# A change to a kernel

A Trainium2 kernel in raw Bass. Each change is traced through the code before it is run; then its result is given, and at the end why.

## The inputs

The reference program's inputs, by name, type and shape:

~~~text
L0_attn_x: float32 [16, 256, 128]
L0_attn_Wq: float32 [4096, 128]
L0_attn_bq: float32 [4096]
L0_attn_Wk: float32 [512, 128]
L0_attn_bk: float32 [512]
L0_attn_Wv: float32 [512, 128]
L0_attn_bv: float32 [512]
L0_attn_Wo: float32 [128, 4096]
L0_attn_bo: float32 [128]
L0_attn_sinks: float32 [64]
L0_ffn_gate_kernel: float32 [128, 16]
L0_ffn_gate_bias: float32 [16]
L0_ffn_w_gate: float32 [16, 128, 64]
L0_ffn_w_up: float32 [16, 128, 64]
L0_ffn_w_down: float32 [16, 64, 128]
L0_ffn_sw_gate: float32 [128, 128]
L0_ffn_sw_up: float32 [128, 128]
L0_ffn_sw_down: float32 [128, 128]
L0_c: float32 [16, 128]
L0_wmod: float32 [128, 768]
L1_attn_wq_lat: float32 [128, 32]
L1_attn_wk_lat: float32 [128, 32]
L1_attn_wv_lat: float32 [128, 32]
L1_attn_wq_heads: float32 [32, 128]
L1_attn_wk_heads: float32 [32, 128]
L1_attn_wv_heads: float32 [32, 128]
L1_attn_w_proj: float32 [128, 128]
L1_attn_b_proj: float32 [128]
L1_ffn_phi_w: float32 [2048, 128]
L1_ffn_phi_b: float32 [2048]
L1_ffn_expert_w: float32 [64, 128, 128]
L1_ffn_expert_b: float32 [64, 128]
L1_c: float32 [16, 128]
L1_wmod: float32 [128, 768]
L2_attn_miu_x: float32 [1, 1, 128]
L2_attn_lambda_: float32 [5, 1, 1, 128]
L2_attn_A_lora: float32 [128, 160]
L2_attn_B_lora: float32 [5, 32, 128]
L2_attn_td_miu: float32 [1, 1, 128]
L2_attn_td_A: float32 [128, 64]
L2_attn_td_B: float32 [64, 128]
L2_attn_u: float32 [2, 64]
L2_attn_Wr: float32 [128, 128]
L2_attn_Wk: float32 [128, 128]
L2_attn_Wv: float32 [128, 128]
L2_attn_Wg: float32 [128, 128]
L2_attn_Wo: float32 [128, 128]
L2_attn_gn_gamma: float32 [128]
L2_attn_gn_beta: float32 [128]
L2_ffn_Wg: float32 [16, 128]
L2_ffn_W1: float32 [16, 128, 128]
L2_ffn_b1: float32 [16, 128]
L2_ffn_W2: float32 [16, 128, 128]
L2_ffn_b2: float32 [16, 128]
L2_ffn_W3: float32 [16, 128, 128]
L2_ffn_b3: float32 [16, 128]
L2_c: float32 [16, 128]
L2_wmod: float32 [128, 768]
L3_attn_Wq: float32 [128, 128]
L3_attn_bq: float32 [128]
L3_attn_Wk: float32 [128, 128]
L3_attn_bk: float32 [128]
L3_attn_Wv: float32 [128, 128]
L3_attn_bv: float32 [128]
L3_attn_Wo: float32 [128, 128]
L3_attn_bo: float32 [128]
L3_ffn_Wg: float32 [8, 128]
L3_ffn_W1: float32 [8, 256, 128]
L3_ffn_W2: float32 [8, 128, 256]
L3_ffn_W3: float32 [8, 256, 128]
L3_c: float32 [16, 128]
L3_wmod: float32 [128, 768]
~~~

## The kernel

This version passes the check below. Parts that the changes do not touch are left out, as marked.

~~~python
from contextlib import ExitStack
import numpy as np
import concourse.bass as bass
from concourse import mybir
F32 = mybir.dt.float32
I32 = mybir.dt.int32
U32 = mybir.dt.uint32
BF16 = mybir.dt.bfloat16
F32R = mybir.dt.float32r
ALU = mybir.AluOpType
ACT = mybir.ActivationFunctionType
AX = mybir.AxisListType.X
P = 128
NB = 16
NT = 32
PHASES = (0, 7)
NEG = -1e30
TW = 11028
CONST = [("ident", 128), ("mwin", 256), ("mcaus", 256), ("ones", 128), ("tri", 128),
# ... lines 20 to 27 left out
SM = [("wlat", 96), ("wq96", 512), ("wk96", 512), ("wv96", 128), ("wproj", 512), ("bproj", 1),
# ... lines 29 to 41 left out
        self.sem, self.n = sem, 0
# ... lines 43 to 51 left out
        self.sem, self.base = sem, base
    def __call__(self, v):
        return self.sem, self.base + v
def past(e, sig, v):
    if v > 0:
        e.wait_ge(sig.sem, sig.base + v)
def done(inst, sig, when=True):
    if when:
        inst.then_inc(sig.sem, 1)
class Region:
    def __init__(self, ap, width_):
        self.ap, self.w, self.at = ap, width_, 0
# ... lines 64 to 68 left out
    def many(self, n, w):
        return [self.get(w) for _ in range(n)]
def views(tile, spec, at=0):
# ... lines 72 to 78 left out
def sems(k, kind, **totals):
    out = {}
    for n, total in totals.items():
        key = f"{kind}_{n}"
        if key not in k.counted:
            k.counted[key] = [k.ctx.enter_context(k.nc.semaphore(key)), 0]
        sem, base = k.counted[key]
        out[n] = Sig(sem, base)
        k.counted[key][1] = base + total
    return out
def again(k, kind, **names):
    return {n: sems(k, kind, **{old: total})[old] for n, (old, total) in names.items()}
def setup(nc, ctx, dram, out):
# ... lines 92 to 94 left out
    sem = lambda n: ctx.enter_context(nc.semaphore(n))
    one = lambda n: Sig(sem(n), 0)
# ... lines 97 to 108 left out
    k.C_tile = sb("C", width(CONST))
    k.C = views(k.C_tile, CONST)
# ... lines 111 to 122 left out
    k.bank = [ctx.enter_context(nc.psum_tensor(f"ps{i}", [P, 512], F32)) for i in range(8)]
# ... lines 124 to 127 left out
def transpose(k, e, out, in_):
    return e.transpose(out, in_, k.C["ident"])
# ... lines 130 to 141 left out
    r.at = width(MODS)
# ... lines 143 to 181 left out
    c.then(e.scalar_tensor_tensor(out=b, in0=g, scalar=-1.0, in1=g, op0=ALU.mult, op1=ALU.max))
# ... lines 183 to 186 left out
def gate_rows_plan(k, l, no):
    g = K()
    g.l, g.no = l, no
    g.col = k.modT[:, 96 * l + 80:96 * l + 96]
    return g
def gate_rows_pe(k, g, e, hs, banks, js=range(4)):
    for h in hs:
        past(e, k.s_rows, 4 * g.no + h - 1)
        for j in js:
            b = 4 * h + j
            done(e.matmul(banks[h % 2][:, 128 * j:128 * j + 128], g.col[:, b:b + 1].broadcast_to([P, 128]),
                          k.C["ident"], start=True, stop=True), k.s_row, j == 3)
# ... lines 199 to 210 left out
    region.at = n0
# ... lines 212 to 248 left out
def group_root_dve(k, n, e, B, part):
    c, at = k.cd, slice(4 * B, 4 * B + 4)
    v, y, t = n.v1[:, at], n.rstd[:, at], n.v2
    if part == 0:
# ... lines 253 to 277 left out
    for b in (2 * B, 2 * B + 1):
        e.activation(k.HT[:, b * 256:(b + 1) * 256], bank[:, (b % 2) * 256:(b % 2) * 256 + 256], ACT.Identity,
                     scale=k.modT[:, n.s_c + 16 + b:n.s_c + 17 + b],
                     bias=k.modT[:, n.s_c + b:n.s_c + b + 1]).then_inc(k.s_h.sem, 1)
def attention_plan(k, l, no, w, t_w):
    a = K()
    a.l, a.w, a.t_w, a.no = l, w, t_w, no
    a.nG, a.HG, a.d, a.CH = 8, 8, 64, 4
    a.scale = a.d ** -0.5
    a.groups, a.units = NB * a.nG, 2 * NB * a.nG
    R, G, W = Region(k.T, TW), Region(k.gbbc, 2048), Region(k.W3, width(SM))
    a.qT, a.kT = R.many(2, 1024), R.many(2, 512)
    a.nv = 3
    a.va = G.many(a.nv, 256)
    a.bk = R.get(a.nG // 2)
# ... lines 293 to 299 stand in the diff
    a.nsink = R.get(64)
    b_ = k.bank
    a.Sb, a.side, a.acc = b_[0:3], b_[6], b_[7]
    a.Ob = b_[3], b_[5]
    a.Tb = (b_[4], b_[3]), (b_[5], b_[4])
    a.uses = {}
# ... lines 306 to 312 stand in the diff
def attention_ahead(a, n):
    out = [("q0", n + 1)] if n + 1 < a.groups else []
    out += [attention_side(a, n)] if attention_side(a, n) else []
    return out + ([("q1", n + 1)] if n + 1 < a.groups else [])
def attention_side(a, n):
    step, of = ("v", n + 1) if n % 2 else ("k", n + 2)
    return (step, of) if of < a.groups else None
def attention_rounds(a):
    for n in range(a.groups + 2):
        group = lambda lag: n - lag if 0 <= n - lag < a.groups else None
        ahead = n + 1 if n + 1 < a.groups else None
        yield group(0), group(1), group(2), ahead, attention_side(a, n)
def attention_pe(k, a, e):
    s, w = a.s, a.w
    h0 = 16 * a.no
# ... lines 328 to 340 left out
                              w["wv"][:, 64 * g:64 * g + 128], start=True, stop=True), s["side"], j == 1)
        else:
            j = int(step[1])
            for c in range(2):
                done(e.matmul(a.side[:, 256 * c:256 * c + 256],
                              w["wq"][:, 512 * g + 128 * (2 * j + c):512 * g + 128 * (2 * j + c) + 128], x,
                              start=True, stop=True), s["side"], c == 1)
    def scores(i):
        n, s4 = divmod(i, 2)
        q, kt = a.qT[n % 2], a.kT[n // 2 % 2]
        e.wait_ge(*s["free"](taken(f"q{s4}", n)))
        e.wait_ge(*s["keys"](n // 2 + 1))
        past(e, s["masked"], 3 * i)
        for p, qt, j, last in ((0, 0, 0, 0), (1, 1, 0, 0), (0, 0, 1, 0), (1, 1, 1, 1), (0, 1, 0, 0), (1, 0, 0, 0),
                               (0, 1, 1, 1), (1, 0, 1, 1)):
# ... lines 356 to 369 stand in the diff
            if c == 0 and i % 2 == 0:
                past(e, s["even"], i)
            elif c == 0 or i % 2 == 0:
                past(e, s["o"], i - 1)
            else:
                e.wait_ge(*s["odd"](2 * i))
            for h in range(4):
                at = 512 * c + 128 * h
                done(transpose(k, e, a.Tb[i % 2][c][:, 128 * h:128 * h + 128], a.Pr[i % 4][:, at:at + 128]), s["turn"],
                     h == 3)
    def out(n):
        b, g = divmod(n, a.nG)
        past(e, s["x"], b)
        e.wait_ge(*s["o"](2 * n + 2))
        for c in range(a.CH):
            done(e.matmul(a.acc[:, 0:256], w["wo"][:, (g * a.CH + c) * 128:(g * a.CH + c + 1) * 128],
                          a.oT[n % 2][:, 256 * c:256 * c + 256], start=(g == 0 and c == 0),
                          stop=(g == a.nG - 1 and c == a.CH - 1)), s["out"], c == a.CH - 1)
    def values(i):
        v, pt, bank = a.va[i // 4 % a.nv], a.PT[i % 2], a.Ob[i % 2]
        g0 = 64 * (i // 2 % 2)
        e.wait_ge(*s["odd"](2 * i + 2))
        e.wait_ge(*s["even"](i + 1))
        for c in range(3):
# ... lines 394 to 401 stand in the diff
    for n, turning, leaving, ahead, kv in attention_rounds(a):
        if n is not None:
            scores(2 * n)
        if leaving is not None:
            values(2 * leaving)
            values(2 * leaving + 1)
        if n is not None:
            scores(2 * n + 1)
        if turning is not None:
            turn(2 * turning)
        if ahead is not None:
            project("q0", ahead)
        if leaving is not None:
            out(leaving)
        if kv is not None:
            project(*kv)
        if turning is not None:
            turn(2 * turning + 1)
        if ahead is not None:
            project("q1", ahead)
        if leaving is not None and leaving % a.nG == a.nG - 1:
            e.wait_ge(*s["y"](leaving // a.nG + 1))
            for j in range(2):
                done(transpose(k, e, a.acc[:, 128 * j:128 * j + 128], a.yT[:, 128 * j:128 * j + 128]), s["yread"], j == 1)
def attention_dve(k, a, e):
    s, w, c_ = a.s, a.w, k.cd
    e.wait_ge(*k.s_h(16 * a.no + 16))
    e.wait_ge(*a.t_w)
    c_.then(e.tensor_scalar(a.nsink, w["sink"], -1.0, None, ALU.mult))
    e.scalar_tensor_tensor(out=a.isold, in0=k.C["ident"], scalar=-NEG, in1=k.C["mwin"][:, 0:128], op0=ALU.mult,
                           op1=ALU.add).then_inc(s["part"].sem, 1)
    e.tensor_tensor(a.isnew, k.C["ident"], k.C["tri"], ALU.add).then_inc(s["part"].sem, 1)
    for r in range(2):
        rows = slice(64 * r, 64 * r + 64)
# ... lines 436 to 447 stand in the diff
                                     w["bq"][:, 4 * g + 2 + c:4 * g + 3 + c], None, ALU.add), s["free"], c == 1)
        elif step == "k":
            kt = a.kT[n // 2 % 2]
            e.tensor_scalar(kt[:, 0:256], a.side[:, 0:256], a.bk[:, g // 2:g // 2 + 1], None,
                            ALU.add).then_inc(s["free"].sem, 1)
        else:
            m = n // 2
            past(e, s["values"], 4 * (m + 1 - a.nv))
            bv = w["bv"][:, 64 * g:64 * g + 128].unsqueeze(1).broadcast_to([P, 2, 128])
            e.tensor_tensor(a.va[m % a.nv].rearrange("p (t w) -> p t w", t=2),
                            a.side[:, 0:256].rearrange("p (t w) -> p t w", t=2), bv, ALU.add).then_inc(s["free"].sem, 1)
# ... lines 459 to 472 stand in the diff
            done(e.tensor_tensor_reduce(sm[:, at:at + 128], src, m, 1.0, -3.0e38, ALU.add, ALU.max, mx[:, col:col + 1]),
                 s["masked"], x == (3 if bank == 2 else 1))
    both = lambda ap: ap.rearrange("p (t h) -> p t h", t=2)
    def parted(t):
        bank = a.Tb[t % 2][0]
        e.wait_ge(*s["turn"](2 * t + 1))
        past(e, s["values"], t - 1)
        for j, is_ in enumerate((a.isold, a.isnew)):
            e.copy_predicated(a.PT[t % 2][:, 512 * j:512 * j + 512].rearrange("p (h w) -> p h w", h=4),
                              is_.unsqueeze(1).broadcast_to([P, 4, 128]).bitcast(I32),
                              bank.rearrange("p (h w) -> p h w", h=4)).then_inc(s["odd"].sem, 1)
    def shift(i):
        ng = a.ngs[i % 4]
        q0 = 8 * (i // 2 % a.nG) + 4 * (i % 2)
        over = lambda ap: ap[:, q0:q0 + 4].unsqueeze(1).broadcast_to([P, 2, 4])
        e.wait_ge(*s["masked"](3 * i + 3))
        past(e, s["exps"], i - 3)
        e.scalar_tensor_tensor(out=both(ng), in0=both(a.mxs[i % 4]), scalar=-a.scale, in1=over(a.nsink), op0=ALU.mult,
                               op1=ALU.min).then_inc(s["shift"].sem, 1)
    def inverse(d):
        den, rin = a.dens[d % 4], a.rins[d % 4]
        e.wait_ge(*s["summed"](d + 1))
        past(e, s["norm"], 2 * (d - 3))
        e.reciprocal(rin, den).then_inc(s["inv"].sem, 1)
    def masks(i):
        past(e, s["exps"], i - 1)
        past(e, s["shift"], i - 3)
# ... lines 500 to 504 left out
    e.memset(a.Sb[2][:, :], 0.0).then_inc(s["part"].sem, 1)
    project("k", 0)
    project("v", 0)
    for n, turning, leaving, ahead, kv in attention_rounds(a):
        if n is not None:
            project("q1", n)
            masks(2 * n)
            shift(2 * n)
# ... lines 513 to 518 left out
        if n is not None:
            shift(2 * n + 1)
        if kv is not None:
            project(*kv)
        last = leaving is not None and leaving % a.nG == a.nG - 1
        b = leaving // a.nG if last else 0
        if last:
# ... lines 526 to 529 left out
        if turning is not None:
            parted(2 * turning + 1)
        if n is not None:
            inverse(2 * n)
        if last:
            x = k.X[:, 256 * b:256 * b + 256]
            e.wait_ge(*s["yread"](b + 1))
            e.tensor_tensor(x, x, a.acc[:, 0:256], ALU.add).then_inc(s["x"].sem, 1)
            e.wait_ge(*s["x"](b + 1))
            stats(k, e, 2 * b)
            stats(k, e, 2 * b + 1)
def attention_act(k, a, e):
    s, w = a.s, a.w
    e.wait_ge(*k.s_h(16 * a.no + 16))
    e.wait_ge(*a.t_w)
# ... lines 545 to 551 stand in the diff
    def weights(i, first, last):
        for x in range(first, last):
            c = 4 + x if x < 4 else x - 4
            at, w_ = 128 * x, 128
            done(e.activation(a.Pr[i % 4][:, at:at + w_], a.Sm[i % 2][:, at:at + w_], ACT.Exp,
                              bias=a.ngs[i % 4][:, c:c + 1], scale=a.scale,
                              accum_out=a.dens[i % 4][:, c:c + 1]), s["exps"], x == 7)
    def turned(i):
        e.wait_ge(*s["turn"](2 * i + 2))
        past(e, s["values"], i - 1)
        e.activation(a.PT[i % 2][:, 1024:1536], a.Tb[i % 2][1][:, :], ACT.Copy, bias=0.0, scale=1.0).then_inc(s["even"].sem, 1)
    def outputs(v):
        m, s4 = divmod(v, 2)
        e.wait_ge(*s["values"](v + 1))
        past(e, s["out"], m - 1)
# ... lines 567 to 569 left out
    def begin(x):
        e.wait_ge(*s["shift"](x + 1))
        past(e, s["turn"], 2 * (x - 3))
        past(e, s["inv"], x - 3)
    def sinks(x):
        e.wait_ge(*s["sshift"](x + 1))
        e.activation(a.ess[x % 4], a.tks[x % 4], ACT.Exp, bias=0.0, scale=1.0).then_inc(s["sexp"].sem, 1)
# ... lines 577 to 589 left out
            weights(2 * n, 3, 6)
        if turning is not None:
            turned(2 * turning)
        if ahead is not None:
            project(ahead)
        if n is not None:
            weights(2 * n, 6, 8)
            sinks(2 * n)
            begin(2 * n + 1)
            weights(2 * n + 1, 0, 2)
        if turning is not None:
            turned(2 * turning + 1)
def attention_pool(k, a, e):
    s, c_ = a.s, k.cq
    e.wait_ge(*k.s_h(16 * a.no + 16))
# ... lines 605 to 610 stand in the diff
        past(e, s["norm"], 4 * n - 6)
        c_.then(e.tensor_copy(kt[0:64, 256:512], kt[64:128, 0:256]))
        c_.hold(e)
        e.tensor_copy(kt[64:128, 256:512], kt[0:64, 0:256]).then_inc(s["keys"].sem, 1)
        e.wait_ge(*s["keys"](n // 2 + 1))
    def sinks(i):
        ng, tk = a.ngs[i % 4], a.tks[i % 4]
        q0 = 8 * (i // 2 % a.nG) + 4 * (i % 2)
        e.wait_ge(*s["shift"](i + 1))
        past(e, s["sexp"], i - 3)
        e.tensor_tensor(tk.rearrange("p (t h) -> p t h", t=2), ng.rearrange("p (t h) -> p t h", t=2),
                        a.w["sink"][:, q0:q0 + 4].unsqueeze(1).broadcast_to([P, 2, 4]), ALU.add).then_inc(s["sshift"].sem, 1)
    both(0)
    sinks(0)
    for i in range(a.units):
# ... lines 626 to 628 left out
        e.wait_ge(*s["exps"](i + 1))
        e.wait_ge(*s["sexp"](i + 1))
        e.tensor_tensor(den, den, a.ess[i % 4], ALU.add).then_inc(s["summed"].sem, 1)
        e.wait_ge(*s["inv"](i + 1))
        for at, c in ((0, 4), (512, 0)):
            pr = a.Pr[i % 4][:, at:at + 512].rearrange("p (h t) -> p h t", h=4)
            e.tensor_tensor(pr, pr, a.rins[i % 4][:, c:c + 4].unsqueeze(2).broadcast_to([P, 4, 128]),
                            ALU.mult).then_inc(s["norm"].sem, 1)
        if i % 4 == 0 and i // 2 + 2 < a.groups:
            both(i // 2 + 2)
PARTS = ("q0", "k0", "q1", "k1")
AHEAD_UNITS = 9
def heads_plan(k, l, no, causal, w, t_w, norm):
    a = K()
    a.l, a.no, a.causal, a.w, a.t_w, a.norm = l, no, causal, w, t_w, norm
# ... lines 644 to 647 left out
    R, G = Region(k.T, TW), Region(k.gbbc, 2048)
# ... lines 649 to 656 left out
    a.lats, a.oN, a.oc, a.yT = G.many(2, 256), G.many(2, 256), G.many(2, 256), G.many(2, 256)
# ... lines 658 to 661 left out
    for step in a.steps:
        if step[0] not in ("far", "near0", "near1", "mb", "norm", "stats"):
            a.uses[step] = len(a.uses)
    n = len(a.uses)
    a.s = sems(k, "h", side=n, free0=(n + 1) // 2, free1=n // 2, far=4 * a.slots, near=4 * a.slots, max=4 * a.slots,
# ... lines 667 to 672 left out
def heads_steps(a):
    misc = {0: (("q0", 8), ("k0", 8), ("stats", -12)), 1: (("out", -9), ("nat0", -5), ("nat1", -5)),
            2: (("mt", 2), ("q1", 6), ("k1", 6)), 3: (("v", 1), ("back", -7), ("x", -11), ("lat", 9))}
    yield "wo", 0
    for s in range(-9, a.slots + 9):
# ... lines 678 to 685 left out
        if 0 <= s < ROOTS + 2:
            yield "norm", s
        if s == ROOTS + 2:
            yield "ht", 7
        for i, (step, ahead) in enumerate(misc[s % 4]):
# ... lines 691 to 710 left out
def heads_pe(k, a, e, steps):
    s, w = a.s, a.w
    e.wait_ge(*a.t_w)
    for step, n in steps:
        if step in ("mb", "stats", "norm"):
            pass
        elif step == "ht":
            group_turn_pe(k, a.norm, e, n, heads_room(a, e, step, n))
# ... lines 719 to 740 left out
        elif step in ("near0", "near1"):
# ... lines 742 to 744 left out
            for qt in range(2):
                for p in range(2):
                    r = slice(32 * (2 * h + p), 32 * (2 * h + p) + 32)
                    if qt == 0:
                        past(e, s["max"], 4 * n + 2 * h + p - 1)
                    at, width_ = qt * a.w1, 256 if qt else a.w1
                    o = a.near[p][:, at:at + width_]
                    done(e.matmul(o, q[r, to + 128 * qt:to + 128 * qt + 128], kk[r, to:to + width_],
                                  start=True, stop=True), s["near"], qt == 1)
# ... lines 754 to 768 left out
        elif step in ("lat", "q0", "q1", "k0", "k1", "v"):
# ... lines 770 to 789 left out
        elif step == "mt":
            o = heads_room(a, e, step, n)
            e.wait_ge(*s["mb"](n + 1))
            for qt in range(2):
                done(transpose(k, e, o[:, 128 * qt:128 * qt + 128], a.mb[n % 2][:, 128 * qt:128 * qt + 128]), s["side"],
                     qt == 1)
        elif step in ("nat0", "nat1"):
            qt = int(step[3])
            o = heads_room(a, e, step, n)
            for c in range(4):
                e.wait_ge(*heads_taken(a, "pv", 4 * n + c))
                done(transpose(k, e, o[:, 128 * c:128 * c + 128],
                               a.oT[n % 2][:, 256 * c + 128 * qt:256 * c + 128 * qt + 128]), s["side"], c == 3)
        elif step == "back":
            o = heads_room(a, e, step, n)
            for qt in range(2):
                e.wait_ge(*heads_taken(a, f"nat{qt}", n))
                done(transpose(k, e, o[:, 128 * qt:128 * qt + 128], a.oN[n % 2][:, 128 * qt:128 * qt + 128]), s["side"],
                     qt == 1)
# ... lines 809 to 827 left out
def heads_enter_dve(k, a, e):
    s, w, c_ = a.s, a.w, k.cd
    e.wait_ge(*a.t_w)
    c_.then(e.tensor_reduce(a.msel, k.C["ident"].rearrange("p (g x t) -> p x g t", g=4, t=2)[:, 0:4, :, :],
# ... lines 832 to 835 left out
    turned = k.C["ident"].rearrange("p (g c d) -> p c g d", g=2, c=2)
# ... lines 837 to 842 left out
    for c in range(4):
        done(e.tensor_scalar(a.pick[:, 128 * c:128 * c + 128], k.C["ones"], a.msel[:, c:c + 1], -1.0, ALU.mult, ALU.mult),
             s["ready"], c == 3)
def heads_dve(k, a, e, steps):
# ... lines 847 to 849 left out
    for step, n in steps:
        if step == "norm":
# ... lines 852 to 855 left out
            if n < ROOTS:
                group_root_dve(k, a.norm, e, 7, n)
            else:
                group_rows_dve(k, a.norm, e, 7, ((0, 1), (2, 3))[n - ROOTS])
        elif step in ("near0", "near1"):
            b, c = divmod(n, 4)
            mx = a.mx[b % 2].rearrange("p (q g c) -> p q g c", q=2, g=4)
            for p in range(2):
                g = 2 * int(step[4]) + p
                e.wait_ge(*s["near"](4 * n + g + 1))
                if a.causal:
                    past(e, s["max"], 4 * n + g - 1)
                    e.tensor_tensor_reduce(a.junk[p][:, 0:128], a.near[p][:, 0:128], k.C["mcaus"][:, 128:256], 1.0,
                                           -3.0e38, ALU.add, ALU.max, mx[:, 0, g, c:c + 1])
                    e.tensor_tensor_reduce(a.junk[p][:, 128:384], a.near[p][:, 128:384], k.C["mcaus"], 1.0, -3.0e38, ALU.add,
# ... lines 871 to 874 left out
        elif step in PARTS and not a.causal:
# ... lines 876 to 910 left out
        elif step in ("nat0", "nat1"):
            qt = int(step[3])
            o3 = a.oN[n % 2][:, 128 * qt:128 * qt + 128].rearrange("p (h w) -> p h w", w=8)
# ... lines 914 to 917 left out
            c_.then(e.reciprocal(a.rin[qt], n3[:, :, 8]))
            c_.hold(e)
            e.tensor_tensor(o3, n3[:, :, 0:8], a.rin[qt].unsqueeze(2).broadcast_to([P, 16, 8]),
# ... lines 921 to 932 left out
def heads_act(k, a, e, steps):
# ... lines 934 to 936 left out
    for step, n in steps:
        if step == "ht":
            o, free = heads_filled(a, e, step, n)
            group_out_act(k, a.norm, e, n, o)
# ... lines 941 to 954 left out
        elif step in PARTS:
# ... lines 956 to 958 left out
            sign, mask = k.C["split"][:, at:at + 1], k.C["split"][:, at + 1:at + 2]
# ... lines 960 to 996 left out
    for step, n in steps:
        if step in PARTS:
# ... lines 999 to 1014 left out
def rank(c, q, vals, n, C, out):
    C4 = C.rearrange("p (t e j) -> p t e j", e=n, j=n)
# ... lines 1017 to 1041 left out
def gate_groups_plan(k, f, r, big):
# ... lines 1043 to 1045 left out
    f.C = big.get(4096).bitcast(BF16)
    f.one, f.row, f.later = [r.get(64).bitcast(BF16) for _ in range(2)], r.get(64).bitcast(BF16), r.get(256).bitcast(BF16)
    r.at = n0
    f.ranks = k.bank[4]
def gate_groups_pool(k, f, e):
    e.wait_ge(*k.s_aggr(32 * f.no + 32))
    for one, by in zip(f.one, (1.0, -1.0)):
        e.tensor_scalar(one, k.C["ident"], by, None, ALU.mult).then_inc(f.s["ready"].sem, 1)
# ... lines 1054 to 1059 left out
def gate_ranks_pe(k, f, e, js):
    o = f.ranks
    for j in js:
# ... lines 1063 to 1067 left out
        e.matmul(o[:, 32 * j + 32:512], f.one[0], f.C[:, 512 * j + 32 * j + 32:512 * j + 512], start=False, stop=False)
        x = j + 1
        done(e.matmul(o[:, 0:32 * x].rearrange("p (e t) -> p e t", t=32), f.one[1],
                      f.C[:, 0:512 * x].rearrange("p (e c t) -> p e c t", c=16, t=32)[:, :, x], start=False,
                      stop=(x == 15)), f.s["ranked"], x == 15)
def gate_groups_dve(k, f, q, between):
    c, l, w = k.cd, f.l, f.w
    s, m, g, gr, x_, wt, den, C = f.g
# ... lines 1076 to 1099 left out
    rank(c, q, g3, 4, C, gr3)
# ... lines 1101 to 1112 left out
    for j in range(15):
        x = 32 * j + 32
        q.tensor_tensor(f.C[:, 512 * j + x:512 * j + 512].rearrange("p (e t) -> p e t", t=NT),
# ... lines 1116 to 1119 left out
    c.then(q.scalar_tensor_tensor(out=wt, in0=f.ranks[:, :], scalar=4.0, in1=m, op0=ALU.is_lt, op1=ALU.mult))
# ... lines 1121 to 1131 left out
def fold_plan(k, l, no, gate, t_w, r):
# ... lines 1133 to 1137 left out
    r.at = 1024
# ... lines 1139 to 1142 left out
    f.acc, f.turn, f.turned = (k.bank[4], k.bank[5]), k.bank[6], k.bank[7]
    f.w2 = f.w["w2"].rearrange("p (x r d) -> p x r d", x=8, r=2)
    f.crow = k.crow
    f.s = sems(k, "f", logits=1, gexp=1, comb=1, ready=19, beats=15, ranked=1, gated=72, lifted=72, silu=72, hidden=72,
# ... lines 1147 to 1172 left out
def fold_pe(k, f, e):
# ... lines 1174 to 1176 left out
    for u in range(72 + FOLD_LAG):
# ... lines 1178 to 1189 left out
        for g in fold_turns(u):
# ... lines 1191 to 1194 left out
            for j in range(4):
                done(transpose(k, e, f.turn[0:16, 128 * j:128 * j + 128], f.comb[:, 4 * g + j, :]), s["ctp"], j == 3)
        d = u - FOLD_LAG
        if d >= 0:
            B, x_e = divmod(d, 9)
            hh = f.h[d % len(f.h)]
            if x_e == 7 and B:
                past(e, k.s_h, (16 * f.norm.no + 2 * B - 2) if B > 1 else 0)
                group_turn_pe(k, f.norm, e, B - 1, f.turned)
# ... lines 1204 to 1217 left out
def fold_act(k, f, e):
# ... lines 1219 to 1221 left out
    for u in range(72 + FOLD_LAG):
# ... lines 1223 to 1226 left out
        for g in fold_turns(u):
# ... lines 1228 to 1230 left out
            e.activation(f.cT[g % 2][0:16, :], f.turn[0:16, :], ACT.Copy, bias=0.0,
                         scale=1.0).then_inc(s["ct"].sem, 1)
        B, x_e = divmod(u - FOLD_LAG, 9)
        if x_e == 8 and B >= 1:
            group_out_act(k, f.norm, e, B - 1, f.turned)
# ... lines 1236 to 1238 left out
def fold_dve(k, f, e):
# ... lines 1240 to 1271 left out
    for u in range(FOLD_LAG, 72 + FOLD_LAG + 1):
# ... lines 1273 to 1281 left out
        elif B and x_e in (2, 3, 4):
            group_root_dve(k, f.norm, e, B - 1, x_e - 2)
        elif B and x_e in (5, 6):
            group_rows_dve(k, f.norm, e, B - 1, ((0, 1), (2, 3))[x_e - 5])
# ... lines 1286 to 1293 left out
def moe_plan(k, l, no, gate, t_w, r):
# ... lines 1295 to 1302 left out
    f.yb, f.turn, f.E = k.bank[4:7], k.bank[7], 16
    f.cT = big.ap[:, 1024:5120]
    u = 8 * f.E
    f.s = sems(k, "f", logits=1, gexp=1, comb=1, ready=19, beats=15, ranked=1, gated=u, lifted=u, silu=u, hidden=u, half=8,
# ... lines 1307 to 1314 left out
def moe_pe(k, f, e):
    s, w, l, E = f.s, f.w, f.l, f.E
    for sem, v in f.ends:
        e.wait_ge(sem, v)
    for u in range(8 * E + MOE_LAG):
# ... lines 1320 to 1330 left out
        for g in moe_turns(u):
# ... lines 1332 to 1335 left out
            past(e, k.s_h, (16 * f.norm.no + 2 * g - 4) if g > 2 else 0)
            for j in range(4):
                done(transpose(k, e, f.turn[0:16, 128 * j:128 * j + 128], f.comb[:, 4 * g + j, :]), s["ctp"], j == 3)
        if u >= MOE_LAG:
# ... lines 1340 to 1343 left out
            if x_e == 13 and B:
                e.wait_ge(*s["ct"](min(B + 2, 8)))
                past(e, k.s_h, (16 * f.norm.no + 2 * B - 2) if B > 1 else 0)
                group_turn_pe(k, f.norm, e, B - 1, f.turn)
            if x_e == 0:
                past(e, s["sum"], v - 3)
                e.wait_ge(*s["ct"](B + 1))
                for j in range(4):
                    i = 4 * B + j
                    done(e.matmul(f.yb[(v - 1) % 3][:, 128 * j:128 * j + 128], f.cT[0:16, 128 * i:128 * i + 128],
                                  w["b2"][0:16, :], start=True, stop=True), s["half"], j == 3)
# ... lines 1355 to 1364 left out
def moe_act(k, f, e):
# ... lines 1366 to 1368 left out
    for sem, v in f.ends:
        e.wait_ge(sem, v)
    for u in range(8 * E + MOE_LAG):
# ... lines 1372 to 1377 left out
        for g in moe_turns(u):
            e.wait_ge(*s["ctp"](g + 1))
            e.activation(f.cT[0:16, 512 * g:512 * g + 512], f.turn[0:16, :], ACT.Copy, bias=0.0,
                         scale=1.0).then_inc(s["ct"].sem, 1)
        B, x_e = divmod(u - MOE_LAG, E)
        if x_e == 14 and B >= 1:
            group_out_act(k, f.norm, e, B - 1, f.turn)
# ... lines 1385 to 1387 left out
def moe_dve(k, f, e):
    s, w, l, E, c_ = f.s, f.w, f.l, f.E, k.cd
    for sem, v in f.ends:
# ... lines 1391 to 1402 left out
    at = [None] * 4
    for u in range(MOE_LAG, 8 * E + MOE_LAG):
# ... lines 1405 to 1410 left out
        A = f.acc[B % 2]
        v = d + B + 1
        if x_e == 0:
            e.wait_ge(*s["half"](B + 1))
# ... lines 1415 to 1418 left out
        for j in range(4):
            a, src = A[:, 128 * j:128 * j + 128], f.yb[v % 3][:, 128 * j:128 * j + 128]
            e.wait_ge(*at[j])
            m = e.scalar_tensor_tensor(out=a, in0=src, scalar=f.comb[:, 4 * B + j, x_e:x_e + 1], in1=a, op0=ALU.mult,
# ... lines 1423 to 1431 left out
        elif B and 6 <= x_e < 9:
            group_root_dve(k, f.norm, e, B - 1, x_e - 6)
        elif B and 9 <= x_e < 13:
            group_rows_dve(k, f.norm, e, B - 1, (x_e - 9,))
# ... lines 1436 to 1460 left out
def pick_plan(k, l, no, gate, t_w, r):
# ... lines 1462 to 1465 left out
    f.S, f.Y, f.A, f.E0 = r.many(4, 256)
    f.mx, f.need, f.c8 = r.many(3, 8)
    f.rows, f.crow = r.get(256), r.get(2)
    f.sg, f.kk, f.pr, f.thr, f.mrow, f.zero = r.many(6, 1)
    f.state, f.ways, f.mask = r.get(2), r.many(2, 4), r.get(2)
    f.two, f.run, f.dst, f.pre = r.many(4, 512)
# ... lines 1472 to 1483 left out
    f.spread, f.block, f.same = free.get(144), free.get(128), free.get(64).bitcast(BF16)
# ... lines 1485 to 1489 left out
    f.s = sems(k, "f", logits=1, gexp=1, gated=16, lifted=16, silu=16, hidden=16, down=8)
    f.s |= again(k, "soft", by_pool=("gather", 2), by_dve=("sel", 4), by_pe=("mT", 3), stored=("mb", 1))
    f.s |= sems(k, "p", asked=COUNTS + 2, answered=COUNTS + 2, shifted=1, numbers=1, numbered=1, turned=16, taken=16, split=1,
# ... lines 1493 to 1515 left out
def pick_pe(k, f, e):
    s, w, banks = f.s, f.w, (k.bank[5], k.bank[6])
    for sem, v in f.ends:
# ... lines 1519 to 1523 left out
    for n in range(COUNTS):
# ... lines 1525 to 1530 left out
        elif n == 1:
            e.matmul(k.bank[7][:, 0:128], k.C["ones"], k.C["tri"], start=True, stop=True)
        elif n == 2:
            e.matmul(k.bank[7][:, 128:256], k.C["tri"], k.C["ones"], start=True, stop=True).then_inc(s["numbers"].sem, 1)
# ... lines 1535 to 1547 left out
    e.matmul(banks[0][:, :], k.C["tri"], f.two, start=True, stop=True)
    e.matmul(banks[1][:, :], k.C["ones"], f.two, start=True, stop=True).then_inc(s["answered"].sem, 1)
# ... lines 1550 to 1552 left out
    for i in range(NT):
        one = f.is_lo[i % 8].rearrange("p (n e) -> p n e", e=8)
# ... lines 1555 to 1558 left out
        if i == 8:
            e.wait_ge(*s["asked"](COUNTS + 2))
            e.matmul(k.bank[6][:, 0:8], k.C["ones"], f.c8, start=True, stop=True).then_inc(s["answered"].sem, 1)
# ... lines 1562 to 1586 left out
    for sem, v in f.ends:
# ... lines 1588 to 1617 left out
def pick_dve(k, f, q):
    c_, s, banks = k.cd, f.s, (k.bank[5], k.bank[6])
    S, Y, A, E0 = f.S, f.Y, f.A, f.E0
# ... lines 1621 to 1624 left out
    for sem, v in f.ends:
        q.wait_ge(sem, v)
    c_.then(q.memset(f.zero, 0.0))
# ... lines 1628 to 1632 left out
    def count(values, against):
        c_.hold(q)
        q.tensor_scalar(A, values, against, None, ALU.is_ge, ALU.add,
# ... lines 1636 to 1640 left out
    count(f.rows, f.zero)
# ... lines 1642 to 1676 left out
    half = lambda ap: ap.rearrange("p (x c) -> p x c", x=2)
# ... lines 1678 to 1680 left out
    z, src, dst = 1, f.run, f.dst
    while z < NT:
        c_.hold(q)
        c_.then(q.tensor_copy(half(dst)[:, :, 0:8 * z], half(src)[:, :, 0:8 * z]))
        c_.then(q.tensor_tensor(half(dst)[:, :, 8 * z:256], half(src)[:, :, 8 * z:256], half(src)[:, :, 0:256 - 8 * z],
                                ALU.add))
        src, dst = dst, src
        z *= 2
    c_.hold(q)
    c_.then(q.tensor_scalar(need, src[:, 248:256], -1.0, 512.0, ALU.mult, ALU.add))
    c_.then(q.tensor_tensor(half(f.pre)[:, :, 8:256], half(f.pre)[:, :, 8:256], half(src)[:, :, 0:248], ALU.add))
# ... lines 1692 to 1703 left out
    c_.then(q.scalar_tensor_tensor(out=Y, in0=Y, scalar=1.0, in1=B, op0=ALU.add, op1=ALU.mult))
# ... lines 1705 to 1715 left out
    at = lambda ap: ap.rearrange("p (t h e) -> p t h e", h=4, e=8)
# ... lines 1717 to 1732 left out
                        ALU.is_equal).then_inc(s["one"].sem, 1)
# ... lines 1734 to 1767 left out
def pick_pool(k, f, e):
# ... lines 1769 to 1778 left out
    cp.then(e.affine_select(f.block, f.block, [[16, 8], [0, 16]], ALU.is_ge, 0.0, base=15, channel_multiplier=-1))
# ... lines 1780 to 1786 left out
    src = f.E0
    for v in range(3):
        cp.then(e.tensor_copy(f.parts[v], src))
        cp.hold(e)
        if v < 2:
            cp.then(e.tensor_copy(back, f.parts[v]))
            cp.hold(e)
            cp.then(e.tensor_tensor(r, src, back, ALU.subtract))
            cp.hold(e)
            src = r
# ... lines 1797 to 1819 left out
def soft_plan(k, no, *t_w):
# ... lines 1821 to 1831 left out
    r.at = n1
# ... lines 1833 to 1836 left out
    r.at = n1
    f.ET = [r.get(8192), f.w["ew"]]
    rw.at = 0
    f.dl, f.mT = rw.many(2, 512), rw.get(512)
    f.mb, f.yo, f.all = rw.many(2, 512), rw.many(2, 512), rw.many(2, 512)
    f.s1 = sems(k, "soft", turned=8, htok_a=4, htok_d=4, bias_a=1, bias_d=1, logits=4 * NT, taken=4 * NT, max=NT, slot=NT,
                shift=NT, exps=NT, inv=NT, soft=NT, gather=NT)
    f.s2 = sems(k, "soft", xt=1, turned=4, stats=1, std=1, norm=1, tanh=1, back=4, copied=4, y=4, yt=4)
    f.s3 = sems(k, "soft", turned=8, mT=8, sel=8, mb=8, logits=128, shift=128, exps=128, added=8, total=8, inv=16, soft=128,
                comb=128, gate=8, x=8)
    f.s3["yt"] = sems(k, "s3", yt=8)["yt"]
# ... lines 1848 to 1850 left out
    for sem, v in f.t_w:
        e.wait_ge(sem, v)
def soft_pe(k, f, e):
    s, w, bank = f.s1, f.w, k.bank
# ... lines 1855 to 1896 left out
    turn = bank[7]
    e.wait_ge(*f.s2["yt"](4))
    def most(B):
        past(e, s["mb"], B)
        past(e, s["x"], B - 2)
        for j in range(4):
            i = 4 * B + j
            done(transpose(k, e, turn[0:32, 128 * j:128 * j + 128], f.mxn[:, 32 * i:32 * i + 32]), s["turned"], j == 3)
    def spread(B):
        e.wait_ge(*s["mT"](B + 1))
        e.matmul(turn[:, :], k.C["sel32"][0:32, :], f.mT[0:32, :], start=True, stop=True).then_inc(s["sel"].sem, 1)
    most(0)
    spread(0)
    for n in range(SOFT_STEPS):
        B, t = divmod(n, 16)
        if n < 128:
            past(e, s["shift"], n - 2)
            e.matmul(bank[n % 3][:, :], w["phi"][:, 128 * t:128 * t + 128], k.HT[:, 512 * B:512 * B + 512], start=True,
                     stop=True).then_inc(s["logits"].sem, 1)
        if t == 1 and 1 <= B <= 8:
# ... lines 1917 to 1919 left out
            e.matmul(bank[3 + b % 2][:, :], k.C["same32"], f.all[b % 2], start=True, stop=True).then_inc(s["total"].sem, 1)
# ... lines 1921 to 1929 left out
        if t == SOFT_LAG + 1 and 0 <= b < 8:
            e.wait_ge(*s["gate"](b + 1))
            e.wait_ge(*s["mb"](min(b + 3, 8)))
            for j in range(4):
                done(transpose(k, e, turn[:, 128 * j:128 * j + 128], f.yo[b % 2][:, 128 * j:128 * j + 128]), s["yt"], j == 3)
# ... lines 1935 to 1938 left out
def soft_dve(k, f, e):
    s, w, bank, c_ = f.s1, f.w, k.bank, k.cd
    turn = bank[7]
# ... lines 1942 to 1946 left out
    e.scalar_tensor_tensor(out=f.bias, in0=w["phib"][0:16, :], scalar=k.C["split"][0:16, 1:2], in1=f.bias.bitcast(F32),
                           op0=ALU.mult, op1=ALU.subtract).then_inc(s["bias_d"].sem, 1)
    for i in range(NT + 1):
        if i < NT:
            e.wait_ge(*s["taken"](4 * i + 4))
            past(e, s["shift"], i - 1)
            e.tensor_reduce(f.small[i % 2], f.L[i % 2].rearrange("p (n q) -> p n q", q=32), AX,
                            ALU.max).then_inc(s["max"].sem, 1)
        if i >= 1:
            d = i - 1
            e.wait_ge(*s["exps"](d + 1))
            past(e, s["inv"], d - 1)
# ... lines 1959 to 1961 left out
            e.reciprocal(f.small[4 + d % 2], f.small[2 + d % 2]).then_inc(s["inv"].sem, 1)
# ... lines 1963 to 1985 left out
    for t in range(16):
        done(e.tensor_scalar(f.xs2[:, 128 * t:128 * t + 128], f.xs[:, 128 * t:128 * t + 128], f.mv[:, 2 * t:2 * t + 1],
                             f.sd[:, t:t + 1], ALU.subtract, ALU.mult), s["norm"], t == 15)
# ... lines 1989 to 1998 left out
    for n in range(SOFT_STEPS):
        B, t = divmod(n, 16)
        if n < 128:
            e.wait_ge(*s["logits"](n + 1))
            e.wait_ge(*s["mb"](B + 1))
            past(e, s["exps"], n - 1)
            e.tensor_tensor(f.dl[n % 2], bank[n % 3][:, :], f.mb[B % 2], ALU.subtract).then_inc(s["shift"].sem, 1)
        if t in (2, 3) and 1 <= B <= 8:
            b, h = B - 1, slice(256 * (t - 2), 256 * (t - 2) + 256)
            e.wait_ge(*s["total"](b + 1))
            e.reciprocal(bank[3 + b % 2][:, h], bank[3 + b % 2][:, h]).then_inc(s["inv"].sem, 1)
        m = n - 16 - SOFT_LAG + 1
        if 0 <= m < 128:
            b, c = divmod(m, 16)
            E_ = f.ET[b % 2][:, 512 * c:512 * c + 512]
            e.wait_ge(*s["inv"](2 * b + 2))
            e.tensor_tensor(E_, bank[3 + b % 2][:, :], E_, ALU.mult).then_inc(s["soft"].sem, 1)
        b = B - 2
        if t == SOFT_LAG + 2 and 0 <= b < 8:
            x = k.X[:, 512 * b:512 * b + 512]
            e.wait_ge(*s["yt"](b + 1))
            e.tensor_tensor(x, x, turn[:, :], ALU.add).then_inc(s["x"].sem, 1)
# ... lines 2021 to 2023 left out
def soft_act(k, f, e):
    s, w, bank = f.s1, f.w, k.bank
# ... lines 2026 to 2029 left out
    e.activation(f.bias, w["phib"][0:16, :], ACT.Copy, scale=k.C["split"][0:16, 0:1])
    e.activation(f.eighths, k.C["ones"][0:16, :], ACT.Copy, scale=0.125).then_inc(s["bias_a"].sem, 1)
    for i in range(NT + 1):
        if i < NT:
            past(e, s["slot"], i - 1)
            past(e, s["shift"], i - 1)
# ... lines 2036 to 2038 left out
        if i >= 1:
            e.wait_ge(*s["shift"](i))
            e.activation(f.E[(i - 1) % 4], f.E[(i - 1) % 4], ACT.Exp).then_inc(s["exps"].sem, 1)
# ... lines 2042 to 2044 left out
    e.wait_ge(*s["norm"](1))
# ... lines 2046 to 2052 left out
    def spread(B):
        e.wait_ge(*s["sel"](B + 1))
        past(e, s["shift"], 16 * (B - 1))
# ... lines 2056 to 2058 left out
    for n in range(SOFT_STEPS):
        B, t = divmod(n, 16)
        if n < 128:
            e.wait_ge(*s["shift"](n + 1))
            past(e, s["comb"], n - 31)
            e.activation(f.ET[B % 2][:, 512 * t:512 * t + 512], f.dl[n % 2], ACT.Exp,
                         bias=w["phic"][:, t:t + 1]).then_inc(s["exps"].sem, 1)
# ... lines 2066 to 2077 left out
def soft_pool(k, f, e):
    s = f.s1
    soft_enter(k, f, e)
    for i in range(NT + 1):
        if i < NT:
            e.wait_ge(*s["max"](i + 1))
            past(e, s["gather"], i - 3)
            e.tensor_tensor(f.E[i % 4].rearrange("p (n q) -> p n q", q=32), f.L[i % 2].rearrange("p (n q) -> p n q", q=32),
                            bc(f.small[i % 2], 32), ALU.subtract).then_inc(s["shift"].sem, 1)
        if i >= 1:
            d = i - 1
            e3 = f.E[d % 4].rearrange("p (n q) -> p n q", q=32)
            e.wait_ge(*s["inv"](d + 1))
# ... lines 2091 to 2093 left out
    for n in range(128):
        B, t = divmod(n, 16)
        E = f.ET[B % 2]
        if t == 0:
            continue
        e.wait_ge(*s["exps"](n + 1))
# ... lines 2100 to 2109 left out
def rwkv_plan(k, no, w, *t_w):
# ... lines 2111 to 2113 left out
    f.s = sems(k, "r1", **dict.fromkeys(("zero", "proj", "ra", "rd", "decay", "lev", "prod", "merge", "off",
        "ym", "yo", "st", "dx", "xm", "one", "rk", "root"), 0))
    f.s2 = sems(k, "r2", **dict.fromkeys(("normed", "turned", "yn", "yt", "x", "yg"), 0))
# ... lines 2117 to 2125 left out
    f.lev = [k.C["lev"][:, 128 * i:128 * i + 128] for i in range(8)]
# ... lines 2127 to 2130 left out
    for sem, v in f.t_w:
# ... lines 2132 to 2142 left out
def merged(f, B, i, hd):
# ... lines 2144 to 2173 left out
    return k.bank[BACKS[B][i] if B in BACKS else 7]
def rwkv_front_pe(k, f, e, B):
# ... lines 2176 to 2199 left out
    def gates(*hs):
        for h in hs if B == 0 else ():
            for j in range(4):
                m = e.matmul(k.bank[h][:, 128 * j:128 * j + 128],
                             k.modT[:, 224 + 4 * h + j:225 + 4 * h + j].broadcast_to([P, 128]), k.C["ident"],
# ... lines 2205 to 2233 left out
def rwkv_pairs_pe(k, f, e, B):
    s = f.s
    for i in range(9):
# ... lines 2237 to 2247 left out
        elif i == 0:
            past(e, *merged(f, B - 1, 7, 1))
        else:
            past(e, *merged(f, B, i - 2, 1))
# ... lines 2252 to 2261 left out
def rwkv_y_pe(k, f, e, B):
# ... lines 2263 to 2266 left out
    past(e, *merged(f, B, 7, 1))
# ... lines 2268 to 2308 left out
    bank = lambda i: k.bank[4 + (13 * B + i) % 3]
# ... lines 2310 to 2345 left out
def rwkv_pairs_act(k, f, e, B):
    s = f.s
    def merge(i):
        h = 1 << (i - 1)
        for hd in range(2):
# ... lines 2351 to 2353 left out
            past(e, *merged(f, B, i - 1, 1))
# ... lines 2355 to 2380 left out
        done(e.activation(c, c, ACT.Identity, scale=f.sd[:, n:n + 1], bias=f.nm[:, n:n + 1]), s["normed"], q == 7)
# ... lines 2382 to 2396 left out
    bank = lambda i: k.bank[4 + (13 * B + i) % 3]
# ... lines 2398 to 2424 left out
def rwkv_pairs_dve(k, f, e, B):
# ... lines 2426 to 2428 left out
    def merge(i):
        for hd in range(2):
# ... lines 2431 to 2437 left out
            else:
                past(e, *merged(f, B, i - 1, hd))
                e.copy_predicated(o3, mk.bitcast(I32), b3).then_inc(s["merge"].sem, 1)
    e.wait_ge(*s["zero"](4))
# ... lines 2442 to 2482 left out
    c, at = k.cd, slice(8 * B, 8 * B + 8)
# ... lines 2484 to 2530 left out
    e.memset(f.Pq, 1.0).then_inc(f.s["one"].sem, 1)
    e.memset(f.Qq, 1.0).then_inc(f.s["one"].sem, 1)
# ... lines 2533 to 2540 left out
def rwkv_pool(k, f, e):
    rwkv_enter(k, f, e)
    for t in f.Rr + f.Kr:
        e.memset(t, 0.0).then_inc(f.s["zero"].sem, 1)
    rwkv_rounds(lambda B: rwkv_front_pool(k, f, e, B), lambda B: rwkv_pairs_pool(k, f, e, B),
                lambda B: rwkv_back_pool(k, f, e, B))
def program(nc, dram, out, phases):
    ctx = ExitStack()
    with ctx:
# ... lines 2550 to 2558 left out
        g0 = gate_rows_plan(k, 0, 0)
        ln[1] = layernorm_plan(k, 0, 1, 1, r1, 1)
        f0 = fold_plan(k, 0, 1, g0, d["l0f"], r1)
        ln[2] = f0.norm = layernorm_plan(k, 1, 0, 2, f0.big)
# ... lines 2563 to 2572 left out
        ln[6] = f3.norm = layernorm_plan(k, 3, 0, 6, f3.big)
# ... lines 2574 to 2613 left out
        def _(e):
# ... lines 2615 to 2618 left out
            gate_rows_pe(k, g0, e, range(4), (k.bank[7], k.bank[6]))
# ... lines 2620 to 2686 left out
def _constants():
# ... lines 2688 to 2702 left out
    return {
        "ident": np.eye(128), "mwin": np.concatenate([old, caus], 1),
# ... lines 2705 to 2710 left out
    at = 0
# ... lines 2712 to 2732 left out
def _layouts(i):
    A = {n: np.asarray(v) for n, v in i.items()}
# ... lines 2735 to 2767 left out
    col = lambda n: A[n].reshape(-1)
    g["sm"] = {
# ... lines 2770 to 2772 left out
        "miux": col("L2_attn_miu_x"), "lam": A["L2_attn_lambda_"].reshape(5, 128).T, "A": A["L2_attn_A_lora"],
        "B": cat([_put(128, 32 * f if f < 4 else 0, Bl[f]) for f in range(5)], 1),
        "tdmiu": col("L2_attn_td_miu"), "tdA": A["L2_attn_td_A"], "tdB": A["L2_attn_td_B"], "u": col("L2_attn_u"),
# ... lines 2776 to 2806 left out
~~~

## The check

Each version is built for the chip and then run in the instruction-level simulator with its race detector on. The run must end, and the outputs must be finite and agree with the reference within bounds. A version can fail by a data race, a semaphore race, a deadlock, NaN or inf, wrong values, a read of memory that it has not written, or a refusal by the build. The simulator fills memory that was never written with NaN and refuses most reads of bytes that still belong to an earlier tile.

## Change 1, to the kernel above

~~~diff
--- before.py
+++ after.py
@@ -293,7 +293,7 @@
     a.Sm = R.many(2, 1024)
     a.Pr = R.many(2, 1024) + W.many(2, 1024)
     a.PT = [W.get(1536), k.W2[:, width(L0F):width(L0F) + 1536]]
-    a.isold, a.isnew = G.many(2, 128)
+    a.isold, a.isnew, a.turnedmask = G.many(3, 128)
     a.mxs, a.ngs, a.ess, a.dens, a.rins, a.tks = (R.many(4, 8) for _ in range(6))
     a.oT = R.many(2, a.CH * 256)
     a.yT = G.get(256)
@@ -306,7 +306,7 @@
     for part, n in [("q0", 0), ("k", 0), ("v", 0), ("q1", 0)] + [u for n in range(a.groups) for u in attention_ahead(a, n)]:
         a.uses[part, n] = len(a.uses)
     u = a.units
-    a.s = sems(k, "a", zero=2, part=5, keys=a.groups // 2, early=u, half=3 * u, merged=2 * u, masked=3 * u, shift=u, sshift=u, exps=u, sexp=u, inv=u, norm=2 * u, turn=2 * u,
+    a.s = sems(k, "a", zero=4, part=5, keys=a.groups // 2, early=2 * u, half=6 * u, merged=2 * u, masked=3 * u, shift=u, sshift=u, exps=u, sexp=u, inv=u, norm=2 * u, turn=2 * u,
                even=u, odd=2 * u, values=u, o=u, side=len(a.uses), free=len(a.uses), out=a.groups, y=NB, yread=NB, x=NB)
     a.s |= again(k, "soft", summed=("gather", u))
     return a
@@ -356,14 +356,15 @@
             r, c = slice(64 * p, 64 * p + 64), 2 * s4 + j
             o = a.Sb[p][:, 256 * j:256 * j + 256] if qt else a.Sb[2][:, 256 * p + 128 * j:256 * p + 128 * j + 128]
             if (p, qt, j) == (1, 0, 0):
-                e.wait_ge(*s["early"](i + 1))
+                e.wait_ge(*s["early"](2 * i + 2))
             k0 = 256 * (n % 2 ^ p)
             for x in range(2):
-                k1, k2 = (64 * x, 192 + 64 * x) if qt else (0, 64 + 64 * x)
-                m = e.matmul(o[64 * x:64 * x + 64, k1:k2], q[r, 256 * c + 128 * qt + 64 * x:256 * c + 128 * qt + 64 * x + 64],
+                y = x if qt else x ^ j
+                k1, k2 = (64 * y, 192 + 64 * y) if qt else (0, 64 + 64 * y)
+                m = e.matmul(o[64 * x:64 * x + 64, k1:k2], q[r, 256 * c + 128 * qt + 64 * y:256 * c + 128 * qt + 64 * y + 64],
                              kt[r, k0 + k1:k0 + k2], start=True, stop=True)
-                done(m, s["half"], last and x == 1)
-                done(m, s["early"], (p, qt, j, x) == (0, 0, 1, 1))
+                done(m, s["half"], last)
+                done(m, s["early"], (p, qt, j) == (0, 0, 1))
     def turn(i):
         for c in range(2):
             e.wait_ge(*s["norm"](2 * i + c + 1))
@@ -394,8 +395,14 @@
             x = pt[:, 512 * c:512 * c + 512].rearrange("p (a r q) -> p r a q", a=2, r=2)
             at, tile = (256, c) if c < 2 else (0, 0)
             for r in range(2):
-                done(e.matmul(bank[64 * r:64 * r + 64, at:at + 256], v[:, 128 * tile + g0:128 * tile + g0 + 64], x[:, r],
-                              start=(c != 1), stop=(c != 0)), s["values"], c == 2 and r == 1)
+                o = bank[64 * r:64 * r + 64, at:at + 256]
+                if c < 2 or r == 0:
+                    e.matmul(o, v[:, 128 * tile + g0:128 * tile + g0 + 64], x[:, r], start=(c != 1), stop=(c != 0))
+                    continue
+                for q in range(2):
+                    done(e.matmul(o.rearrange("p (a q) -> p a q", a=2)[:, :, 64 * q:64 * q + 64],
+                                  v[:, 128 * tile + g0:128 * tile + g0 + 64], x[:, r, :, 64 - 64 * q:128 - 64 * q],
+                                  start=True, stop=True), s["values"], q == 1)
     for step in ("q0", "k", "v", "q1"):
         project(step, 0)
     e.wait_ge(*s["part"](5))
@@ -436,12 +443,12 @@
         e.tensor_copy(a.bk[rows, :], w["bk"].rearrange("p (m r) -> p r m", r=2)[rows, r]).then_inc(s["part"].sem, 1)
     c_.hold(e)
     e.wait_ge(*s["part"](4))
-    e.wait_ge(*s["zero"](2))
+    e.wait_ge(*s["zero"](4))
     def project(step, n):
         g = n % a.nG
         e.wait_ge(*s["side"](a.uses[step, n] + 1))
         if step != "v":
-            past(e, s["half"], 6 * (n - 1) if step == "q1" else 6 * (n - 2))
+            past(e, s["half"], 12 * (n - 1) if step == "q1" else 12 * (n - 2))
         if step == "q1":
             for c in range(2):
                 done(e.tensor_scalar(a.qT[n % 2][:, 512 + 256 * c:768 + 256 * c], a.side[:, 256 * c:256 * c + 256],
@@ -459,14 +466,14 @@
     old = k.C["mwin"][:, 0:128].unsqueeze(1).broadcast_to([P, 2, 128])
     def merge(i, bank):
         tiles = a.Sb[bank].rearrange("p (h t w) -> p t h w", h=2, t=2)
-        e.wait_ge(*s["half"](3 * i + (1 if bank == 1 else 3)))
+        e.wait_ge(*s["half"](6 * i + (2 if bank == 1 else 6)))
         e.copy_predicated(tiles[:, 0], old.bitcast(I32), tiles[:, 1]).then_inc(s["merged"].sem, 1)
     def mask(i, bank):
         sm, mx = a.Sm[i % 2], a.mxs[i % 4]
-        e.wait_ge(*(s["half"](3 * i + 3) if bank == 2 else s["merged"](2 * i + 2 - bank)))
+        e.wait_ge(*(s["half"](6 * i + 6) if bank == 2 else s["merged"](2 * i + 2 - bank)))
         for x in range(4 if bank == 2 else 2):
             if bank == 2:
-                at, src, m, col = 512 + 128 * x, a.Sb[2][:, 128 * x:128 * x + 128], k.C["mwin"][:, 128:256], x
+                at, src, m, col = 512 + 128 * x, a.Sb[2][:, 128 * x:128 * x + 128], a.turnedmask if x % 2 else k.C["mwin"][:, 128:256], x
             else:
                 h = 2 * bank + x
                 at, src, m, col = 128 * h, a.Sb[bank][:, 256 * x:256 * x + 128], k.C["mcaus"][:, 0:128], 4 + h
@@ -545,7 +552,7 @@
     def project(n):
         g = n % a.nG
         e.wait_ge(*s["side"](a.uses["q0", n] + 1))
-        past(e, s["half"], 6 * (n - 1))
+        past(e, s["half"], 12 * (n - 1))
         for c in range(2):
             done(e.activation(a.qT[n % 2][:, 256 * c:256 * c + 256], a.side[:, 256 * c:256 * c + 256], ACT.Identity,
                               bias=w["bq"][:, 4 * g + c:4 * g + c + 1], scale=1.0), s["free"], c == 1)
@@ -605,6 +612,11 @@
     e.wait_ge(*a.t_w)
     for pt in a.PT:
         e.memset(pt[:, 0:1024], 0.0).then_inc(s["zero"].sem, 1)
+    for x in range(2):
+        e.wait_ge(*s["zero"](2 + x))
+        e.tensor_copy(a.turnedmask[64 * x:64 * x + 64, :],
+                      k.C["mwin"][64 - 64 * x:128 - 64 * x, 128:256]).then_inc(s["zero"].sem, 1)
+    e.wait_ge(*s["zero"](4))
     def both(n):
         kt = a.kT[n // 2 % 2]
         e.wait_ge(*s["free"](a.uses["k", n] + 1))
~~~

### Trace

1. The diff, hunk by hunk.
 - Plan: `a.turnedmask`, a third 128-column slot in G (`k.gbbc`); `a.yT` moves up by 128.
 - Totals: `zero` 2 to 4, `early` u to 2u, `half` 3u to 6u.
 - `scores`: a new index `y = x if qt else x ^ j`; `half` and `early` are incremented for both x.
 - `values`: for c=2, r=1 the matmul splits into two 64-query pieces.
 - DVE: `zero` wait 4, `half` waits doubled, and bank 2 uses `a.turnedmask` for odd x.
 - ACT: `half` wait 12*(n-1).
 - Pool: two half-tile copies from `mwin` into `turnedmask`, with waits.

2. Space in G. `a.va` takes 3*256 = 768, isold/isnew/turnedmask take 384 and reach 1152, and yT takes 256 and reaches 1408. The region holds 2048. The G takers between `va` and `yT` are all printed, so it fits.

3. Is anyone still using columns 1024:1152 of gbbc when Pool writes them early? Pool first waits `k.s_h(16 * a.no + 16)` and `a.t_w`, the same gate after which DVE writes isold in the neighbouring columns. Within attention the old owner of those columns was yT, which now lies at 1152:1408, so no overlap arises inside the phase. Gate rows use banks 7 and 6, which are `a.acc` and `a.side`. Where their copies into gbbc stand is left out. The last DVE read of turnedmask precedes the last `masked`, which feeds exps, norm, turn, values and out, so PE work issued after attention follows it.

4. Scores, with j=0. y = x, and everything is as before. With qt=0, j=1, x=0: y=1, columns (0,128), stationary `q[..., +64:+128]`, output rows 0:64. With x=1: y=0, columns (0,64), output rows 64:128. The tile's query halves are swapped. The stationary slice is 64 wide and the output 64 partitions at 0 or 64, so both operands are legal.

5. Do rows 64:128, columns 64:128 of the j=1 blocks hold something readable? No matmul writes them. `e.memset(a.Sb[2][:, :], 0.0)` fills the whole bank and increments `part`, and PE waits `part`(5) before its rounds. `start=True` clears bits, not data, as the Trainium skill's PSUM page states. So these cells stay 0.0 for all 256 units.

6. Does the mask match the swap? The block index in `mask` is x, with source `128 * x`. PE writes at `256 * p + 128 * j`, so x = 2p+j and x%2 = j. Turnedmask rows 0:64 come from `mwin[64:128, 128:256]` (queries 64..127) and rows 64:128 from `mwin[0:64, 128:256]` (queries 0..63). Columns 128:256 of mwin are `caus`. For rows 64:128, columns 64:128 are future keys and masked, so 0.0 plus the mask value vanishes in Exp. The mask follows the rows.

7. Are the statistics still consistent? Maximum, ngs, dens, ess and rins are all [row, head column]. `nsink` and `w["sink"]` are sliced by head column. The filling of sink rows is left out, but 64 columns for 64 heads makes it a per-head value. Each row's shift, sum and scaling use that same row, so the swap carries through unchanged until the transpose.

8. Turn and values. Pr columns 512+128h hold the qt=0 tile of head h. The transpose puts the row order into columns, and `turned` copies it into PT 1024:1536. In `values` c=2, `(a r q)` gives h = 2a+r, and h = 2p+j, so r = j. For r=1, PT columns 64:128 hold queries 0..63. The q=0 piece writes output columns 0:64 from `x[:, 1, :, 64:128]`; q=1 writes 64:128 from 0:64. This undoes the swap for both a. Key partitions were never permuted, so `v` stays right. The mid pieces c=0,1 use qt=1 columns, where y = x.

9. Does the second piece's `start=True` spoil anything? It clears bits over the bank in quadrants 64r:64r+64. The c=0/c=1 accumulation at columns 256:512 is complete by then, and the q=0 piece is not accumulated onto again. The data remains. Output shape [64,2,64] equals the moving shape [128,2,64] in free size, 128 elements, within one bank. `values` rises once, on q==1; matmuls complete in program order, so that covers all of them.

10. Counts of `half`. The last flags sit on (1,1,1), (0,1,1), (1,0,1), each with two x: 6 per unit. Bank 1 is complete at 6i+2, and the wait is 6i+2. Bank 0 is complete at 6i+4 and bank 2 at 6i+6; both wait 6i+6. Unit 0: 2 and 6; unit 100: 602 and 606; unit 255: 1532 and 1536 = 6u. The final base agrees.

11. Counts of `early`. Two increments at (0,0,1) per unit, and the wait before (1,0,0) is 2i+2. Unit 0 waits 2, unit 255 waits 512 = 2u. This wait matters: the tensor-engine rules forbid different row tiles of one tiling mode in one bank and 32-partition quadrant together, and p=0 and p=1 both write bank 2 on the same quadrants. Both column halves of the p=0 work are now counted. Its increments precede the wait in PE order, so no deadlock arises.

12. Buffer-reuse waits. q1 and q0 of group n overwrite qT last used by group n-2, which ends after 2n-2 units: 6*(2n-2) = 12*(n-1). k at even n overwrites kT of groups n-4 and n-3, ending after 2n-4 units: 12*(n-2). For n=2 the q wait is 12, exactly group 0; for n=127 it is 1512. The waits are exact doublings of the old ones with the same meaning, so no new cycle.

13. `zero`. Two PT memsets give 2. The first copy waits `zero`(2) and makes 3; the second waits 3 and makes 4; Pool then waits 4. The total declared is 4, so a later phase's base is right. DVE waits 4 before any `mask`, so every byte of turnedmask is written under that name before its first read.

14. Are the Pool copies legal? Source partitions 64:128 go to 0:64 and the reverse, SBUF only. `both` performs the same kind of half move with kt. The GPSIMD page warns of reading what another core wrote in the preceding Pool instruction; here the source is the constant mwin, which no Pool instruction writes. The DMA wait for C is left out, but s_h rests on transposes that used `k.C["ident"]`.

15. Other users of the swapped layout? `parted` touches PT 0:1024 only, the qt=1 part. `merge` touches banks 0 and 1. The body of `masks` is partly left out and calls names whose meaning is unchanged.

16. Weighing. No fault was found in indices, counts, ordering or space. The riskiest new access is the DVE read of `a.turnedmask`, closed by `e.wait_ge(*s["zero"](4))`; the riskiest arithmetic is the unswap, closed by `x[:, r, :, 64 - 64 * q:128 - 64 * q]`. Some risk remains in the unseen uses of gbbc. The forecast is that the version passes.

Verdict before the run: it passes the check (chance of passing: 88 in 100).

### Result

The version passed the check. It also gave the right result on a Trainium2 chip.

## Why change 1 passed

A near version failed with a data race:

~~~text
RaceCondition: Serialization hazard (Pool instruction with Q7 core 4 writing SBUF partitions 64-79 then Pool instruction with Q7 core 0 writing SBUF partitions 64-79): the earlier instruction is Pool instruction #6 and engine Pool is only synchronized with Pool instructions through #4 when the current instruction issues; two Q7 cores both reading, or both writing, the same 16 SBUF partitions at the same time can corrupt data and hang the Pool engine (seen on trn2 hardware). Make the Pool engine wait for the earlier instruction's completion before it issues the current one.
Earlier instruction:
[cut]
~~~

From that version to this one:

~~~diff
--- before.py
+++ after.py
@@ -307,6 +307,5 @@
         a.uses[part, n] = len(a.uses)
     u = a.units
-    a.half = 6
-    a.s = sems(k, "a", zero=2, part=7, keys=a.groups // 2, early=2 * u, half=6 * u, merged=2 * u, masked=3 * u, shift=u, sshift=u, exps=u, sexp=u, inv=u, norm=2 * u, turn=2 * u,
+    a.s = sems(k, "a", zero=4, part=5, keys=a.groups // 2, early=2 * u, half=6 * u, merged=2 * u, masked=3 * u, shift=u, sshift=u, exps=u, sexp=u, inv=u, norm=2 * u, turn=2 * u,
                even=u, odd=2 * u, values=u, o=u, side=len(a.uses), free=len(a.uses), out=a.groups, y=NB, yread=NB, x=NB)
     a.s |= again(k, "soft", summed=("gather", u))
@@ -407,5 +406,5 @@
     for step in ("q0", "k", "v", "q1"):
         project(step, 0)
-    e.wait_ge(*s["part"](7))
+    e.wait_ge(*s["part"](5))
     for n, turning, leaving, ahead, kv in attention_rounds(a):
         if n is not None:
@@ -444,6 +443,6 @@
         e.tensor_copy(a.bk[rows, :], w["bk"].rearrange("p (m r) -> p r m", r=2)[rows, r]).then_inc(s["part"].sem, 1)
     c_.hold(e)
-    e.wait_ge(*s["part"](6))
-    e.wait_ge(*s["zero"](2))
+    e.wait_ge(*s["part"](4))
+    e.wait_ge(*s["zero"](4))
     def project(step, n):
         g = n % a.nG
@@ -615,6 +614,8 @@
         e.memset(pt[:, 0:1024], 0.0).then_inc(s["zero"].sem, 1)
     for x in range(2):
+        e.wait_ge(*s["zero"](2 + x))
         e.tensor_copy(a.turnedmask[64 * x:64 * x + 64, :],
-                      k.C["mwin"][64 - 64 * x:128 - 64 * x, 128:256]).then_inc(s["part"].sem, 1)
+                      k.C["mwin"][64 - 64 * x:128 - 64 * x, 128:256]).then_inc(s["zero"].sem, 1)
+    e.wait_ge(*s["zero"](4))
     def both(n):
         kt = a.kT[n // 2 % 2]
~~~

The easiest place to break is the pair of Pool copies into `a.turnedmask`. The two `memset`s of `pt[:, 0:1024]` span 128 partitions, so Q7 core 4 writes partitions 64-79. The copy for x=1 writes `a.turnedmask[64:128]`. By the settled rule its cores count from start partition 64, so core 0 writes 64-79. Unordered, two cores write the same 16 partitions.

`e.wait_ge(*s["zero"](2 + x))` prevents this. At x=0 it waits for 2, both memsets. At x=1 it waits for 3, the first copy as well. Each copy increments `zero`, for a total of 4.

The near version has no wait in that loop and counts its copies on `part`. Its message names core 4, then core 0, both writing 64-79, with Pool synchronized only through #4 while #6 is outstanding. The likely pair is the second memset and the copy for x=1: the x=0 copy uses only cores 0-3 and writes 0-63. The rule comes from the message. The Trainium skill's GPSIMD page supports it in part: consecutive Pool instructions are not a barrier between cores.

The swap itself also holds. `x ^ j`, the mask chosen by `x % 2`, and `64 - 64 * q` agree, while `half` rises 6 and `early` 2 per unit.

The trace in hindsight. The forecast was right. Steps 4 to 9 decide the values and steps 10 to 13 the counts; recounted, 768+384+256 = 1408, 6u = 1536, 2u = 512 and 12*126 = 1512 all hold. 

Step 14 is incomplete: it tests only whether the copy's source was written by another core. The real risk was write against write on 64-79, memset core 4 against copy core 0. Step 13 lists the waits that close it, 2 then 3, but as bookkeeping, and step 16 names another access as riskiest.

Steps 3, 7 and 14 lean on left-out lines: the earlier users of gbbc, the filling of the sink rows, and the load of C. The pass settles these for this version.

To carry over. When a half-tile Pool instruction that starts at partition 64 is added after full-width Pool instructions, map the Q7 cores from each operand's start partition and require a completion wait wherever different cores write the same 16 partitions, even in unrelated tiles.
